# A change to a kernel

A Trainium2 kernel in raw Bass. Each change is traced through the code before it is run; then its result is given, and at the end why.

## The kernel

This version passes the check below. Parts that the changes do not touch are left out, as marked.

~~~python
from contextlib import ExitStack
import numpy as np
import concourse.bass as bass
from concourse import mybir
F32 = mybir.dt.float32
F32R = mybir.dt.float32r
I32, U32 = mybir.dt.int32, mybir.dt.uint32
ALU = mybir.AluOpType
ACT = mybir.ActivationFunctionType
AX_X = mybir.AxisListType.X
P = 128
BATCH, SEQ, D = 4, 512, 256
SG = 2
KD = D // P
# ... lines 15 to 17 left out
NH2 = BATCH // SG
# ... lines 19 to 22 left out
NH, HP, NS = 64, 8, 128
NP = NH // 2
CL = 64
NC = SEQ // CL
# ... lines 27 to 38 left out
        self.sem, self.first, self.unit = ctx.enter_context(nc.semaphore(name)), 1 + ahead, unit
        every.append(self)
    def at(self, n):
        return n * self.unit + self.first
def split_matmul(e, dst, pairs, start, stop):
    n, c, ins = len(pairs) * 3, 0, None
    for (ah, al), (mh, ml) in pairs:
        for a, m in ((ah, mh), (al, mh), (ah, ml)):
            ins = e.matmul(dst, a, m, start=start and c == 0, stop=stop and c == n - 1,
# ... lines 48 to 50 left out
def build(nc, x_in, w_gu, w_down, w_router, w_att, w_x, w_z, w_dtl, w_dth, a_log, w_out, bias_in, norm_w_in,
          rank_in, ident_in, cst_in, out):
    with ExitStack() as ctx:
# ... lines 54 to 60 left out
        def sb_in(c):
            return lambda name, shape, dt=F32: c.enter_context(nc.sbuf_tensor(name, shape, dt))
# ... lines 63 to 82 left out
        before, every = sb("before", [P, P], F32R), sb("every", [P, P], F32R)
        col = sb("col", [P, 2])
        with ExitStack() as ffn_ctx:
# ... lines 86 to 92 left out
            idx = sb("idx", [P, NH2 * RT * TOPK], U32)
            w8 = sb("w8", [P, NH2 * RT, TOPK])
            owner = sb("owner", [1, NH2 * NBK], I32)
            xt = sb("xt", [P, NH2 * RT, D])
            yk = xt[:, 0:RT, :]
            rank_raw = xt[:, RT:, :].rearrange("p t d -> p (t d)")[:, 0:2 * P + 2]
            xg = [xh[:, :, :].bitcast(F32).rearrange("p k (b d) -> p (k b) d", d=D), xl[:, :, :].bitcast(F32).rearrange("p k (b d) -> p (k b) d", d=D),
                  sb("xg2", [P, 4, D])]
            slot, nth, fourth = (sb(n, [P, RT * TOPK]) for n in ("slot", "nth", "fourth"))
            wd = [sb(f"wd{i}", [NI, D]) for i in range(NWD)]
# ... lines 103 to 105 left out
            ys = [sb(f"ys{i}", [P, 4, D]) for i in range(NYS)]
            acc = [sb(f"acc{i}", [P, D]) for i in range(2)]
# ... lines 108 to 116 left out
        xd, yd = ([nc.dram_tensor(f"{n}{i}", [SLOTS, D], F32, kind="Internal").ap() for i in range(NH2)] for n in ("xd", "yd"))
        watt_dram = nc.dram_tensor("watt_dram", [NP, P, 2, ATW], F32R, kind="Internal").ap().bitcast(F32)
# ... lines 119 to 153 left out
        ones = one[:, :].to_broadcast([P, SEQ])
# ... lines 155 to 169 left out
        row_dram = nc.dram_tensor("row_dram", [NP, 2, ROWW], F32, kind="Internal").ap()
        rr_dram = [nc.dram_tensor(f"rr_dram{i}", [8, SEQ], F32, kind="Internal").ap() for i in range(2)]
        a_const, a_x = arr("a_const"), arr("a_x")
        a_wgu, a_out = arr("a_wgu"), arr("a_out")
        a_zf, a_sc = [arr(f"a_zf{i}") for i in range(NH2)], [soft(f"a_sc{i}") for i in range(NH2)]
# ... lines 175 to 199 left out
        def layernorm_pe(e, r, streams):
# ... lines 201 to 211 left out
            for r, x, xc, sq, xn, h, l, std, rstd, mb, vb in runs:
                e.wait_ge(e_rstd.sem, e_rstd.at(r + 1))
                for t in range(TT):
                    ins = e.matmul(mb[:, t * P:(t + 1) * P], rstd[:, t:t + 1].to_broadcast([P, P]), ident[:, :], start=True, stop=True)
# ... lines 216 to 253 left out
        def route_pe(e, g, h, r):
# ... lines 255 to 274 left out
            for t in range(RT - 1):
                n = RT - 1 - t
                e.matmul(rkb[:, (t + 1) * NE:].rearrange("p (t n) -> p t n", n=NE), every[:, :],
                         chosen[:, t, :].unsqueeze(1).to_broadcast([P, n, NE]), start=False, stop=t == RT - 2, skip_group_check=True)
# ... lines 279 to 290 left out
        def route_dve(e, g, h, r):
# ... lines 292 to 300 left out
            wide = lambda a: a[:, :].unsqueeze(2).to_broadcast([P, RT, NE])
            per_expert = lambda a: a[:, :].unsqueeze(1).to_broadcast([P, RT, NE])
# ... lines 303 to 323 left out
            step(e.tensor_tensor_scan(cumb[:, :], col[:, 1:2].to_broadcast([P, NE]), nblk[:, :], 0.0, ALU.mult, ALU.add))
# ... lines 325 to 353 left out
        def scatter_pool(e, g, t):
            h = g % NH2
            if t == 0:
                e.wait_ge(e_idx.sem, e_idx.at(g + 1))
                e.wait_ge(e_xt.sem, e_xt.at(4 * (g + 1)))
                e.wait_ge(a_zf[h].sem, a_zf[h].at(8))
            for k in range(TOPK):
                c = (h * RT + t) * TOPK + k
                if h == 1:
                    e.wait_ge(e_hh.sem, e_hh.at((g - 1) * NBK + (t * TOPK + k) * 7 // 4))
                e.indirect_dma_start(xd[h], bass.IndirectOffsetOnAxis(idx[:, c:c + 1], 0), xt[:, h * RT + t, :], None).then_inc(a_sc[h].sem, 16)
        def gather_pool(e, g, t):
            h = g % NH2
            if t == 0:
                for i in range(NYS):
                    e.wait_ge(a_ys[i].sem, a_ys[i].at((NBK // 4 * (g + 1) - i + NYS - 1) // NYS))
                e.wait_ge(a_sc[0].sem, a_sc[0].at(RT * TOPK * (g // NH2 + 1)))
# ... lines 371 to 374 left out
        def combine_dve(e, g, t, k):
            h, u = g % NH2, g * RT + t
            w = w8[:, h * RT + t, k:k + 1]
            e.wait_ge(a_yk[k].sem, a_yk[k].at(u + 1))
            if k == 0:
                if u >= 2:
                    e.wait_ge(e_aT.sem, e_aT.at(u - 1))
                e.tensor_scalar(acc[u % 2][:, :], yk[:, k, :], w, None, ALU.mult).then_inc(e_cm.sem, 1)
            else:
                e.wait_ge(e_cm.sem, e_cm.at(u * TOPK + k))
                e.scalar_tensor_tensor(acc[u % 2][:, :], yk[:, k, :], w, acc[u % 2][:, :], ALU.mult, ALU.add).then_inc(e_cm.sem, 1)
        def token_pe(e, g, t):
# ... lines 387 to 389 left out
            for m in range(KD):
                ins = e.transpose(aTb[:, m * P:(m + 1) * P], acc[u % 2][:, m * P:(m + 1) * P], ident[:, :])
            ins.then_inc(e_aT.sem, 1)
        def token_dve(e, g, t):
            u, s, c = g * RT + t, (g % NH2) * SG + t // TT, slice(t % TT * P, t % TT * P + P)
            e.wait_ge(e_aT.sem, e_aT.at(u + 1))
            e.tensor_tensor(xs[:, s, :, c], xs[:, s, :, c], aTb[:, 0:D].rearrange("p (m c) -> p m c", m=KD), ALU.add).then_inc(e_xo.sem, 1)
        LB = NH2 * NBK
        def blocks_pe(e, c):
# ... lines 399 to 402 left out
            def x_in_feature_rows(n):
# ... lines 404 to 408 left out
                for k in range(KD):
                    ins = e.transpose(xTb[n % 2][:, k * P:(k + 1) * P], xg[f % NXG][:, n % 4, k * P:(k + 1) * P], ident[:, :])
# ... lines 411 to 423 left out
            def down(n):
# ... lines 425 to 428 left out
                e.matmul(dnb[n % 2][:, 0:D], hT[n % 2][:, :], wd[n % NWD][:, :], start=True, stop=True).then_inc(e_dn.sem, 1)
            e.wait_ge(e_w8.sem, e_w8.at(NH2 * (c + 1)))
            e.wait_ge(e_xt.sem, e_xt.at(4 * NH2 * (c + 1)))
# ... lines 432 to 434 left out
            for n in range(LB + 2):
                if n + 1 < LB:
                    x_in_feature_rows(n + 1)
                if n < LB:
                    gate_up(n, v[n % 4])
                if 0 <= n - 1 < LB:
                    h_in_rows(n - 1)
                if n >= 2:
                    down(n - 2)
                if n % 4 == 3 and n + 1 < LB:
                    v = owners(n + 1)
                if n % 16 == 8 and n > NBK + 16:
                    token_pe(e, NH2 * c, (n - NBK) // 16 - 1)
            token_pe(e, NH2 * c, RT - 1)
        def blocks_act(e, c):
            B = c * LB
            def feature_rows(n):
                e.wait_ge(e_xgT.sem, e_xgT.at(B + n + 1))
                if B + n >= 2:
                    e.wait_ge(e_gu.sem, e_gu.at(B + n - 1))
                e.activation(xgT[n % 2][:, :, :].rearrange("p k c -> p (k c)"), xTb[n % 2][:, 0:D], ACT.Copy).then_inc(e_xe.sem, 1)
            feature_rows(0)
            for n in range(LB):
                if n + 1 < LB:
                    feature_rows(n + 1)
                e.wait_ge(e_gu.sem, e_gu.at(B + n + 1))
                if B + n >= 2:
                    e.wait_ge(e_hh.sem, e_hh.at(B + n - 1))
                e.activation(sg[n % 2][:, :], gub[n % 2][:, 0:NI], ACT.Silu).then_inc(e_sl.sem, 1)
        def blocks_dve(e, c):
            B = c * LB
            def hidden(n):
                e.wait_ge(e_sl.sem, e_sl.at(B + n + 1))
                if B + n >= 2:
                    e.wait_ge(e_hTm.sem, e_hTm.at(B + n - 1))
                e.tensor_tensor(hh[n % 2][:, :], sg[n % 2][:, :], gub[n % 2][:, NI:NI2], ALU.mult).then_inc(e_hh.sem, 1)
            def hidden_rows(n):
                e.wait_ge(e_hTm.sem, e_hTm.at(B + n + 1))
                if B + n >= 2:
                    e.wait_ge(e_dn.sem, e_dn.at(B + n - 1))
                e.tensor_copy(hT[n % 2][:, :], hTb[0:NI, 0:P]).then_inc(e_hT.sem, 1)
            def y_out(n):
                e.wait_ge(e_dn.sem, e_dn.at(B + n + 1))
                f = (B + n) // 4
                if n % 4 == 0:
                    e.wait_ge(a_ys[f % NYS].sem, a_ys[f % NYS].at(f // NYS))
                e.tensor_copy(ys[f % NYS][:, n % 4, :], dnb[n % 2][:, 0:D]).then_inc(e_ys.sem, 1)
            for n in range(LB + 2):
                if n < LB:
                    hidden(n)
                if 0 <= n - 1 < LB:
                    hidden_rows(n - 1)
                if n >= 2:
                    y_out(n - 2)
                t = (n - NBK - LATE) // 16
                if n >= NBK + LATE and n % 2 == 1 and n < LB:
                    combine_dve(e, NH2 * c, t, (n - LATE) % 16 // 2)
                if n % 16 == 10 and n > NBK + 16:
                    token_dve(e, NH2 * c, (n - NBK) // 16 - 1)
            for k in range(TOPK - LATE // 2, TOPK):
                combine_dve(e, NH2 * c, RT - 1, k)
            token_dve(e, NH2 * c, RT - 1)
        LATE = 4
        by_four = lambda a, m: a[4 * P * m:4 * P * (m + 1), :].rearrange("(p b) d -> p (b d)", b=4)
        def blocks_sp(e, c):
            B = c * LB
            def owners(n):
                e.load(sp_regs, owner[0:1, n:n + 4])
                return [e.snap(v, min_val=0, max_val=NE - 1) for v in sp_regs]
            def load_x(q):
                h, m, r = q // (NBK // 4), q % (NBK // 4), B // 4 + q
                if m == 0:
                    e.wait_ge(a_sc[h].sem, a_sc[h].at(RT * TOPK * (c + 1)))
                if r >= NXG:
                    e.wait_ge(e_xgT.sem, e_xgT.at(4 * (r - NXG + 1)))
                e.dma_start(xg[r % NXG][:, :, :].rearrange("p b d -> p (b d)"), by_four(xd[h], m)).then_inc(a_xg[r % NXG].sem, 16)
            def load_down(n, v):
                if B + n >= NWD:
                    e.wait_ge(e_dn.sem, e_dn.at(B + n - NWD + 1))
                e.dma_start(wd[n % NWD][:, :], w_down[bass.ds(v, 1), :, :].rearrange("a i d -> (a i) d")).then_inc(a_wd[n % NWD].sem, 16)
            def store_y(q):
# ... lines 516 to 522 stand in the diff
            load_down(1, v[1])
            if c == 0:
                e.wait_ge(e_w8.sem, e_w8.at(NH2))
            load_x(0)
            load_x(1)
            for n in range(LB + 4):
                if n + 2 < LB:
                    if n % 4 == 2:
                        v = owners(n + 2)
                    load_down(n + 2, v[(n + 2) % 4])
                if n % 4 == 2 and n >= 6:
# ... lines 534 to 539 stand in the diff
                        presplit_store_sp(e, q - 2)
                    if n % 16 == 6:
                        presplit_load_sp(e, q)
        def presplit_load_sp(e, q):
            for i in range(2):
                e.wait_ge(a_pst[i].sem, a_pst[i].at(q))
                e.dma_start(pw_raw[i][:, :], w_att[q + i]).then_inc(a_praw[i].sem, 16)
        def presplit_store_sp(e, q):
            for i in range(2):
                e.wait_ge(e_plo.sem, e_plo.at(q + i + 1))
                e.dma_start(watt_dram[q + i, :, 0], pw_hi[i][:, :].bitcast(F32)).then_inc(a_pst[i].sem, 16)
                e.dma_start(watt_dram[q + i, :, 1], pw_raw[i][:, :]).then_inc(a_pst[i].sem, 16)
        def presplit_pool(e, q):
            for i in range(2):
                e.wait_ge(a_praw[i].sem, a_praw[i].at(q // 2 + 1))
                e.wait_ge(a_pst[i].sem, a_pst[i].at(q))
                e.tensor_copy(pw_hi[i][:, :], pw_raw[i][:, :]).then_inc(e_phi.sem, 1)
                e.wait_ge(e_phi.sem, e_phi.at(q + i + 1))
                e.tensor_tensor(pw_raw[i][:, :].bitcast(F32R), pw_raw[i][:, :], pw_hi[i][:, :].bitcast(F32), ALU.subtract).then_inc(e_plo.sem, 1)
        def ffn_pe(e, c, r):
            with e.Fori(0, NH2) as h:
                route_pe(e, h + NH2 * c, h, h * SG + r)
            blocks_pe(e, c)
            for t in range(RT):
                token_pe(e, NH2 * c + 1, t)
        def ffn_act(e, c, r):
            with e.Fori(0, NH2) as h:
                route_act(e, h + NH2 * c, h, h * SG + r)
            blocks_act(e, c)
        def ffn_dve(e, c, r):
            with e.Fori(0, NH2) as h:
                route_dve(e, h + NH2 * c, h, h * SG + r)
            blocks_dve(e, c)
            for t in range(RT):
                for k in range(TOPK):
                    combine_dve(e, NH2 * c + 1, t, k)
                token_dve(e, NH2 * c + 1, t)
        def ffn_pool(e, c):
# ... lines 578 to 586 stand in the diff
                    presplit_pool(e, NP // 2 + 2 * t)
            for t in range(RT):
                gather_pool(e, NH2 * c + 1, t)
        def ffn_sp(e, c):
# ... lines 591 to 609 stand in the diff
        a_wb, a_th = [arr(f"a_wb{i}") for i in range(2)], [arr(f"a_th{i}") for i in range(2)]
        a_aw, a_tw = arr("a_aw"), arr("a_tw")
        e_th, e_tu, e_cum = ev("e_th", 1), ev("e_tu"), ev("e_cum")
        e_rnd, e_nfr, e_afr, e_cs = ev("e_rnd"), ev("e_nfr"), ev("e_afr"), ev("e_cs")
        e_xb, e_xcc = ev("e_xb"), ev("e_xcc", 2)
        e_t, e_R, e_D, e_xw, e_xp = ev("e_t", 6), ev("e_R"), ev("e_D"), ev("e_xw"), ev("e_xp")
        e_G, e_M, e_bte, e_bt = ev("e_G"), ev("e_M", 1), ev("e_bte"), ev("e_bt", 4)
        e_S, e_sm, e_H, e_Y, e_yev = ev("e_S", 1), ev("e_sm"), ev("e_H", 2), ev("e_Y", 3), ev("e_yev")
        e_pj, e_X, e_sqs, e_ssm, e_sr = ev("e_pj", 4), ev("e_X", 2), ev("e_sqs", 2), ev("e_ssm", 2), ev("e_sr")
        e_rl, e_p1, e_p2, e_p3, e_p4, e_p5, e_pc = (ev(n) for n in "e_rl e_p1 e_p2 e_p3 e_p4 e_p5 e_pc".split())
        e_z, e_sz, e_yT, e_gt, e_o = (ev(n) for n in "e_z e_sz e_yT e_gt e_o".split())
        W = [bank[4], bank[5], bank[6], bank[7]]
        XBANK = [bank[0], bank[1]]
        SSB, YB = bank[2], bank[3]
        pair_w = lambda w, i, k: [w[:, hl, (i * KD + k) * P:(i * KD + k + 1) * P] for hl in range(2)]
        xpair = [(xh[:, k, :], xl[:, k, :]) for k in range(KD)]
        y4 = lambda a: a.rearrange("p (k h d) -> p k h d", k=NC, h=2 * UN)
        xbanks = [bank[3], W[3], W[0], W[1]]
        def prep_pe(e, b, r):
            def inner(t):
                for k in range(KD):
                    ins = e.matmul(xbanks[t][:, :], xn[:, k, t * P:(t + 1) * P], wx_sb[:, k, :], start=k == 0, stop=k == KD - 1)
                ins.then_inc(e_p2.sem, 1)
            e.wait_ge(a_aw.sem, a_aw.at(6 * (b + 1)))
            for k in range(KD):
                ins = e.matmul(W[0][0:NH, :], wdth_sb[:, k, :], xn[:, k, 0:SEQ], start=k == 0, stop=k == KD - 1)
            for s in range(2):
                for t in range(TT):
                    for k in range(KD):
                        ins = e.matmul(W[1 + s][:, t * P:(t + 1) * P], xn[:, k, t * P + s:(t + 1) * P + s], wdtl_sb[:, k, :],
                                       start=k == 0, stop=k == KD - 1)
            ins.then_inc(e_p1.sem, 1)
            e.wait_ge(e_xl.sem, e_xl.at(KD * (b + 1)))
            A_pe(e, b * NP, 0, b * (NP // 2) + 1)
            inner(0)
            inner(1)
            ss_pe(e, b * NP, 0)
            A_pe(e, b * NP + 1, 1, b * (NP // 2) + 1)
            e.wait_ge(e_pd.sem, e_pd.at(b * PREP_STEPS + 3))
            inner(2)
            inner(3)
            ss_pe(e, b * NP + 1, 1)
            e.wait_ge(e_p4.sem, e_p4.at(b + 1))
            e.nop(nofuse=True)
            for k in range(NC):
                ins = e.matmul(W[2][CL:P, k * CL:(k + 1) * CL], dect[:, k * CL:(k + 1) * CL], ident[0:NH, 0:NH],
                               start=True, stop=True)
            ins.then_inc(e_p5.sem, 1)
            A_pe(e, b * NP + 2, 2, b * (NP // 2) + 2)
        def prep_act(e, b):
            e.wait_ge(e_p1.sem, e_p1.at(b + 1))
            parts = ((sp_e[0:NH, 0, :], W[0][0:NH, :]), (tok(sp_e, 1), steps_of(0)), (tok(sp_e, 2), steps_of(1)))
            for s in range(2):
                ins = e.activation(lamk[:, s], tail_of(s), ACT.Sigmoid)
            ins.then_inc(e_p3.sem, 1)
            for o, i in parts:
                ins = e.activation(o, i, ACT.Abs)
            ins.then_inc(e_pc.sem, 1)
            A_act(e, b * NP, 0, [0])
            e.wait_ge(e_pc.sem, e_pc.at(6 * b + 1))
            e.activation(hm(sp_e), hm(sp_e), ACT.Exp, scale=-1.0)
            e.activation(tm(sp_e), tm(sp_e), ACT.Exp, scale=-1.0).then_inc(e_pc.sem, 1)
            e.activation(neg_a[:, :], neg_a[:, :], ACT.Exp).then_inc(e_pc.sem, 1)
            A_act(e, b * NP, 0, [1])
            e.wait_ge(e_pc.sem, e_pc.at(6 * b + 3))
            e.activation(neg_a[:, :], neg_a[:, :], ACT.Copy, scale=-1.0).then_inc(e_pc.sem, 1)
            e.wait_ge(e_pu.sem, e_pu.at(b + 1))
            e.activation(hm(sp_l), hm(sp_u), ACT.Ln)
            e.activation(tm(sp_l), tm(sp_u), ACT.Ln).then_inc(e_pc.sem, 1)
            A_act(e, b * NP, 0, [2, 3])
            e.wait_ge(e_pc.sem, e_pc.at(6 * b + 5))
            e.wait_ge(e_p6.sem, e_p6.at(b + 1))
            e.activation(alpha, dth, ACT.Exp, scale=neg_a[:, 0:1]).then_inc(e_pc.sem, 1)
            A_act(e, b * NP + 1, 1, [0, 1])
            A_act(e, b * NP + 1, 1, [2, 3])
            e.wait_ge(e_p5.sem, e_p5.at(b + 1))
            src = W[2][CL:P, :].rearrange("p (k a q) -> p k q a", k=NC, a=2)
            e.activation(decay_t[CL:P, :, :, :], src, ACT.Copy).then_inc(e_p3.sem, 1)
        PREP_STEPS = 10
        e_pd, e_pu, e_p6 = ev("e_pd"), ev("e_pu"), ev("e_p6")
# ... lines 690 to 694 left out
        def prep_dve(e, b):
# ... lines 696 to 730 left out
            e.tensor_copy(end_rows[:, :, 1:NC], ends.unsqueeze(1).to_broadcast([NH, 32, NC - 1])).then_inc(e_p4.sem, 1)
# ... lines 732 to 738 left out
            wide = lambda a, t: a[:, t, :].unsqueeze(2).to_broadcast([P, NH, HP])
            for t in range(TT):
                e.wait_ge(e_p2.sem, e_p2.at(TT * b + t + 1))
                src = xbanks[t][:, :].rearrange("p (n d) -> p n d", n=NH)
                e.tensor_tensor(x1[:, :, t, :], src, wide(coef, t), ALU.mult)
                ins = e.tensor_tensor(x2[:, :, t, :], src, wide(gam, t), ALU.mult)
# ... lines 745 to 749 left out
        def attn_load_sp(e, b):
# ... lines 751 to 753 left out
            for dst, src in ((wx_sb, w_x), (wdtl_sb, w_dtl), (wdth_sb, w_dth),
                             (bias, bias_in), (norm_w, norm_w_in), (neg_a, a_log)):
                e.dma_start(dst[:], src).then_inc(a_aw.sem, 16)
# ... lines 757 to 761 left out
        def prep_sp(e, b):
            e.wait_ge(e_p4.sem, e_p4.at(b + 1))
            e.nop(nofuse=True)
            for a in range(2):
# ... lines 766 to 768 left out
                for kp in range(2):
                    dst = row_dram[:, kp, SEQ + a * (SEQ // 2):SEQ + (a + 1) * (SEQ // 2)]
                    s4 = hrow[r, SEQ:2 * SEQ].rearrange("p (t k c) -> p t k c", t=TT, k=2)
                    e.dma_start(dst.rearrange("q (t c) -> q t c", t=TT), s4[:, :, kp, :]).then_inc(a_roww.sem, 16)
# ... lines 773 to 778 left out
        def row_sp(e, dst, q, cols, sem):
            for a in range(2):
                src = row_dram[q] if isinstance(q, int) else row_dram[bass.ds(q, 1)].rearrange("a r w -> (a r) w")
                half = slice(CL * a, CL * a + CL)
                e.dma_start(dst[half, :], src[a:a + 1, cols].to_broadcast([CL, cols.stop - cols.start])).then_inc(sem, 16)
# ... lines 784 to 817 left out
        def A_pe(e, m, j, cnt, parts=range(4)):
            if parts[0] == 0:
                e.wait_ge(a_wb[j % 2].sem, a_wb[j % 2].at(cnt))
            for i in parts:
# ... lines 822 to 835 left out
        def A_act(e, m, j, parts=range(4)):
            if parts[0] == 0:
                e.wait_ge(e_t.sem, e_t.at(2 * (m - 3)))
            for i in parts:
# ... lines 840 to 860 left out
        def R_sp(e, gm, par, cnt):
# ... lines 862 to 873 left out
            for a in range(2):
                src = rr_dram[par].rearrange("(g a) t -> a g t", a=2)[a:a + 1]
                e.dma_start(rr_bc[par][CL * a:CL * a + CL, :, :], src.to_broadcast([CL, 4, SEQ])).then_inc(a_rr[par].sem, 16)
        def F_dve1(e, n, j, cnt):
# ... lines 878 to 881 left out
            for ty, dst in ((0, e_xb), (1, e_xcc)):
                r = rr_bc[par][:, (j % 2) * 2 + ty, :]
                both = xbc[j][:, 2 * ty:2 * ty + 2, :]
                e.tensor_tensor(both, both, r.unsqueeze(1).to_broadcast([P, 2, SEQ]), ALU.mult).then_inc(dst.sem, 1)
        def F_dve2(e, n, j, cnt):
# ... lines 887 to 893 left out
            dend = dk.rearrange("p (c w) -> p c w", w=CL)[:, :, CL - 1:CL].to_broadcast([P, 2 * TT, PW])
            e.scalar_tensor_tensor(xwp[p2][:, :].rearrange("p (c w) -> p c w", w=PW), dend, constant("last_row"),
                                             x1p[j][:, :].rearrange("p (c w) -> p c w", w=PW), ALU.add, ALU.mult).then_inc(e_xw.sem, 1)
        def F_dve3(e, n, j, q, types):
# ... lines 898 to 903 left out
            for ty in types:
                bias_of = lambda i: bias[:, bass.ds(q, 1) if not isinstance(q, int) else slice(q, q + 1), i:i + 1].rearrange("p a c -> p (a c)")
                for o, i in ((R, 2 * ty), (tmp, 2 * ty + 1)):
                    ins = e.scalar_tensor_tensor(o[:, 2 * ty:2 * ty + 2, :], X[:, i, :].unsqueeze(1).to_broadcast([P, 2, SEQ]),
# ... lines 908 to 917 left out
        def XP_act(e, n, j, q):
            e.wait_ge(e_Y.sem, e_Y.at(n - 3))
            for dst, src in ((x1p, x1), (x2p, x2)):
                v = src[:, bass.ds(2 * q, 2) if not isinstance(q, int) else slice(2 * q, 2 * q + 2), :, :]
                for k in range(2):
                    o = dst[j % 4][:, :].rearrange("p (c k d) -> p c k d", c=2 * TT, k=2)[:, :, k, :]
# ... lines 924 to 926 left out
        def K1_pe(e, p, j, with_F, with_T):
# ... lines 928 to 931 left out
            for a in range(2):
                dst, h = W[3 if a == 0 else 0], slice(CL * a, CL * a + CL)
                for k in range(NC):
                    o = dst[CL * (k % 2):CL * (k % 2) + CL, CL * (k // 2):CL * (k // 2) + CL]
# ... lines 936 to 1002 left out
        def Y_dve(e, p, q4, n, nfr_done):
# ... lines 1004 to 1008 left out
            dec = dec.rearrange("p k q a -> p k (q a)").unsqueeze(3).to_broadcast([CL, NC, 2 * UN, HP])
# ... lines 1010 to 1117 left out
        def turn_sp(e, b, it, first, last):
            N, Q, NB = b * NP + it * UN, it * UN, NP // UN
            for j in range(UN):
# ... lines 1121 to 1130 left out
                if not (last and j >= 1):
                    e.wait_ge(e_th.sem, e_th.at(n + 2))
                    e.nop(nofuse=True)
                    src = watt_dram[q + 3] if isinstance(q, int) else watt_dram[bass.ds(q + 3, 1)].rearrange("a p h w -> (a p) h w")
                    e.dma_start(th[(j + 1) % 2][:, :, :].bitcast(F32), src[:, :, BCW:]).then_inc(a_th[(j + 1) % 2].sem, 16)
                if not last:
                    e.wait_ge(e_pj.sem, e_pj.at(4 * (n + 3)))
                    e.nop(nofuse=True)
                    src = watt_dram[q + 4] if isinstance(q, int) else watt_dram[bass.ds(q + 4, 1)].rearrange("a p h w -> (a p) h w")
                    e.dma_start(wb[j % 2][:, :, :].bitcast(F32), src[:, :, 0:BCW]).then_inc(a_wb[j % 2].sem, 16)
# ... lines 1141 to 1227 left out
            e.wait_ge(e_sz.sem, e_sz.at(KI * (b + 1)))
            e.wait_ge(e_yev.sem, e_yev.at((b + 1) * (NP // UN)))
            for f in range(KI):
                for t in range(TT):
                    ins = e.transpose(bank[f][:, t * P:(t + 1) * P], ysb[:, t, f * P:(f + 1) * P], ident[:, :])
                ins.then_inc(e_yT.sem, 1)
            e.wait_ge(e_gt.sem, e_gt.at(KI * (b + 1)))
            for m in range(KD):
                for f in range(KI):
                    ins = e.matmul(bank[4 + m][:, :], wo_sb[:, f, m * P:(m + 1) * P], gated[:, f, :], start=f == 0, stop=f == KI - 1)
                ins.then_inc(e_o.sem, 1)
        def tail_dve(e, b, s):
            e.wait_ge(e_Y.sem, e_Y.at((b + 1) * NP))
            for f in range(KI):
                e.wait_ge(e_sz.sem, e_sz.at(KI * b + f + 1))
                e.wait_ge(e_yT.sem, e_yT.at(KI * b + f + 1))
                e.tensor_tensor(gated[:, f, :], silu_z[f], bank[f][:, :], ALU.mult).then_inc(e_gt.sem, 1)
            for m in range(KD):
                e.wait_ge(e_o.sem, e_o.at(KD * b + m + 1))
                e.tensor_tensor(stream(s)(m), stream(s)(m), bank[4 + m][:, :], ALU.add)
        NCONST = 4
        LNF = NH2 * SG
        seq_of = lambda a, n: a[n:n + 1, :, :, :].rearrange("a p k t -> (a p) k t")
        block = ctx.enter_context(nc.Block())
        def start_signals(e, n):
            for v in signals[n::5]:
                if v.first:
                    e.sem_inc(v.sem, v.first)
        @block.tensor
        def _(e):
            start_signals(e, 0)
            pe_regs.extend(e.alloc_register(f"pe_owner{i}") for i in range(4))
            e.wait_ge(a_const.sem, a_const.at(NCONST))
            e.wait_ge(e_init.sem, e_init.at(3))
            e.wait_ge(a_x.sem, a_x.at(BATCH))
            ffn_pe(e, 0, 0)
            end_phase(e, 0)
            with e.Fori(0, BATCH) as b:
                layernorm_pe(e, b + LNF, [stream(b)])
                e.wait_ge(e_xn.sem, e_xn.at(KD * (b + LNF + 1)))
                prep_pe(e, b, b + LNF)
                pairs_pe(e, b)
                tail_pe(e, b)
                end_phase(e, b + 1)
            ffn_pe(e, 1, LNF + BATCH)
            end_phase(e, BATCH + 1)
        @block.scalar
        def _(e):
            start_signals(e, 1)
            e.wait_ge(a_const.sem, a_const.at(NCONST))
            e.activation(before[:, :], rank_raw[:, 0:P], ACT.Copy)
            e.activation(every[:, :], rank_raw[:, P:2 * P], ACT.Copy)
            e.activation(col[:, :], rank_raw[:, 2 * P:], ACT.Copy).then_inc(e_init.sem, 1)
            e.wait_ge(e_init.sem, e_init.at(3))
            ffn_act(e, 0, 0)
            end_phase(e, 0)
            with e.Fori(0, BATCH) as b:
                layernorm_act(e, b + LNF, [stream(b)], b)
                prep_act(e, b)
                pairs_act(e, b)
                end_phase(e, b + 1)
            ffn_act(e, 1, LNF + BATCH)
            end_phase(e, BATCH + 1)
        @block.gpsimd
        def _(e):
            start_signals(e, 2)
            e.memset(mean_w[:, :], 1.0 / D)
            e.memset(xn[:, :, SEQ:], 0.0)
            e.memset(eps_nm[:, :], EPS_NORM)
            e.memset(magic[:, :], MAGIC)
            e.memset(half_pi[:, :], float(np.pi / 2))
            e.memset(eps_ln[:, :], EPS_LN).then_inc(e_init.sem, 1)
            ffn_pool(e, 0)
            end_phase(e, 0)
            with e.Fori(0, BATCH) as b:
                pairs_pool(e, b)
                end_phase(e, b + 1)
            ffn_pool(e, 1)
            end_phase(e, BATCH + 1)
        @block.vector
# ... lines 1308 to 1313 stand in the diff
            end_phase(e, 0)
            with e.Fori(0, BATCH) as b:
                layernorm_dve(e, b + LNF, [stream(b)], b)
                e.wait_ge(a_aw.sem, a_aw.at(6 * (b + 1)))
                prep_dve(e, b)
                pairs_dve(e, b)
                tail_dve(e, b, b)
                end_phase(e, b + 1)
            ffn_dve(e, 1, LNF + BATCH)
            end_phase(e, BATCH + 1)
        @block.sync
        def _(e):
            start_signals(e, 4)
            sp_regs.extend(e.alloc_register(f"sp_owner{i}") for i in range(4))
            e.dma_start(rank_raw[:, :], rank_in).then_inc(a_const.sem, 16)
            e.dma_start(ident[:, :], ident_in).then_inc(a_const.sem, 16)
            e.dma_start(wr_sb[:, :, :], w_router).then_inc(a_const.sem, 16)
            e.dma_start(cst[:, :], cst_in).then_inc(a_const.sem, 16)
# ... lines 1332 to 1338 stand in the diff
                attn_load_sp(e, b)
                early_sp(e, b)
                prep_sp(e, b)
                pairs_sp(e, b)
                end_phase(e, b + 1)
            ffn_sp(e, 1)
            for s in range(BATCH):
                e.wait_ge(e_xo.sem, e_xo.at(NH2 * RT + (s // SG * SG + SG) * TT))
                e.dma_start(seq_of(out, s), xs[:, s]).then_inc(a_out.sem, 16)
            e.wait_ge(a_out.sem, a_out.at(BATCH))
            end_phase(e, BATCH + 1)
def feature_major(w):
    return np.ascontiguousarray(w.reshape(-1, P, w.shape[1]).transpose(1, 0, 2))
def arrays_of(a):
    x = a["L0_attn_x"].transpose(0, 2, 1).reshape(BATCH, KD, P, SEQ).transpose(0, 2, 1, 3)
    gate_up = np.concatenate([a["L0_ffn_Wg"], a["L0_ffn_Wu"]], axis=2)
    p = np.arange(P)
    rank = np.concatenate([p[:, None] < p[None], np.ones((P, P)), p[:, None], np.ones((P, 1))], axis=1).astype(np.float32)
    def tiles(w, eo):
        w = w.reshape(NP, 2, -1, eo, D).transpose(0, 3, 4, 1, 2).reshape(NP, eo, KD, P, P)
        return w.transpose(0, 3, 1, 2, 4)
    bc = np.concatenate([tiles(a["L0_attn_WB"], 2), tiles(a["L0_attn_WC"], 2)], axis=2).reshape(NP, P, BCW)
    th = tiles(a["L0_attn_Wth"], 1).reshape(NP, P, THW)
    per_row = lambda v: v.reshape(NP, 2, NS // 2, 2).transpose(1, 2, 0, 3).reshape(P, NP, 2)
    bias = np.concatenate([per_row(a["L0_attn_B_bias"]), per_row(a["L0_attn_C_bias"])], axis=2)
    nw = np.concatenate([np.tile(a[w].reshape(NS // 2, 2), (2, 1)) for w in ("L0_attn_Bn_w", "L0_attn_Cn_w")], axis=1)
    by_parity = lambda v: v.reshape(NP, 2, -1).transpose(1, 0, 2).reshape(NH, -1)
    t = np.arange(SEQ) % CL
    shift = (t[None] == p[:, None] % CL + 1).astype(np.float32)
    diag = (t[None] == p[:, None] % CL).astype(np.float32)
    last = (p % CL == CL - 1).astype(np.float32)[:, None]
    head = (p[:, None, None, None, None] // CL == np.arange(2)[None, None, :, None, None]) * np.ones((P, 2, 2, HP, NC - 1))
    chunk = (p[:, None, None, None] // CL == np.arange(2)[None, None, :, None]) * np.ones((P, 2 * TT, 2, HP))
    one_hot = np.zeros((P, P + 6))
    one_hot[p, 6 + p // CL] = 1.0
    cst = np.concatenate([v.reshape(P, -1) for v in (shift, diag, last, head, chunk, one_hot)], axis=1)
    arrays = {
        "x_in": x,
        "w_gu": gate_up.reshape(NE, KD, P, NI2).transpose(2, 0, 1, 3),
        "w_down": a["L0_ffn_Wd"],
        "w_router": feature_major(a["L0_ffn_Wr"].T),
        "w_att": np.concatenate([bc, th], axis=2),
        "w_x": feature_major(a["L0_attn_Wx"].T),
        "w_z": feature_major(a["L0_attn_Wz"].T),
        "w_dtl": feature_major(np.concatenate([a["L0_attn_Wdt"], a["L0_attn_Wlam"]]).T),
        "w_dth": feature_major(by_parity(a["L0_attn_Wdt"]).T),
        "a_log": by_parity(a["L0_attn_A_log"]),
        "w_out": feature_major(a["L0_attn_Wout"].T),
        "bias_in": bias,
        "norm_w_in": nw,
        "rank_in": rank,
        "ident_in": np.eye(P, dtype=np.float32),
        "cst_in": cst.astype(np.float32),
    }
    return {k: np.ascontiguousarray(v) for k, v in arrays.items()}
def kernel(**inputs):
    import concourse.bacc as bacc
    from concourse.bass_utils import run_bass_kernel_spmd
    arrays = arrays_of({k: np.asarray(v) for k, v in inputs.items()})
    nc = bacc.Bacc("TRN2", target_bir_lowering=False, num_devices=1)
    args = [nc.dram_tensor(n, v.shape, mybir.dt.from_np(v.dtype), kind="ExternalInput").ap() for n, v in arrays.items()]
    out = nc.dram_tensor("out_x", (BATCH, P, KD, SEQ), F32, kind="ExternalOutput").ap()
    build(nc, *args, out)
    r = run_bass_kernel_spmd(nc, [arrays], core_ids=[0])
    got = r.results[0]["out_x"]
    return np.ascontiguousarray(got.transpose(0, 3, 2, 1).reshape(BATCH, SEQ, D))
~~~

## The check

Each version is built for the chip and then run in the instruction-level simulator with its race detector on. The run must end, and the outputs must be finite and agree with the reference within bounds. A version can fail by a data race, a semaphore race, a deadlock, NaN or inf, wrong values, a read of memory that it has not written, or a refusal by the build. The simulator fills memory that was never written with NaN and refuses most reads of bytes that still belong to an earlier tile.

## Change 1, to the kernel above

~~~diff
--- before.py
+++ after.py
@@ -516,7 +516,6 @@
                 h, m, r = q // (NBK // 4), q % (NBK // 4), B // 4 + q
                 e.wait_ge(e_ys.sem, e_ys.at(4 * (r + 1)))
                 e.dma_start(by_four(yd[h], m), ys[r % NYS][:, :, :].rearrange("p b d -> p (b d)")).then_inc(a_ys[r % NYS].sem, 16)
-            e.wait_ge(a_zf[1].sem, a_zf[1].at(8))
             e.wait_ge(e_owner.sem, e_owner.at(NH2 * (c + 1)))
             v = owners(0)
             load_down(0, v[0])
@@ -534,6 +533,8 @@
                     store_y(n // 4 - 1)
                 if n % 4 == 0 and n + 8 < LB:
                     load_x(n // 4 + 2)
+                if c == 0 and n % 4 == 1 and n < 32:
+                    zero_fill_sp(e, 1, acc[0][:, :], [n // 4])
                 if c == 0 and n < LB:
                     q = n // 16 * 2
                     if n % 16 == 2 and q > 0:
@@ -578,9 +579,9 @@
             for t in range(RT):
                 scatter_pool(e, NH2 * c, t)
             for t in range(RT):
-                scatter_pool(e, NH2 * c + 1, t)
                 if c == 0:
                     presplit_pool(e, 2 * t)
+                scatter_pool(e, NH2 * c + 1, t)
             for t in range(RT):
                 gather_pool(e, NH2 * c, t)
                 if c == 0:
@@ -591,19 +592,18 @@
             for i in range(4):
                 n = slice(i * NE // 4, (i + 1) * NE // 4)
                 e.dma_start(wgu[:, n], w_gu[:, n]).then_inc(a_wgu.sem, 16)
-            if c == 0:
-                zero_fill_sp(e, 1, 1)
             blocks_sp(e, c)
             if c == 0:
                 presplit_store_sp(e, NP - 2)
                 for i in range(2):
                     e.wait_ge(a_pst[i].sem, a_pst[i].at(NP))
-        def zero_fill_sp(e, h, w):
+        def zero_fill_sp(e, h, zeros, parts):
             n = SLOTS // P // 8
-            for i in range(8):
+            w = zeros.shape[1]
+            for i in parts:
                 dst = xd[h].rearrange("(p b) d -> p (b d)", p=P)[:, i * n * D:(i + 1) * n * D]
-                src = xg[2][:, 0:w, :].rearrange("p a d -> p (a d)").unsqueeze(1).to_broadcast([P, n // w, w * D])
-                e.dma_start(dst.rearrange("p (b d) -> p b d", d=w * D), src).then_inc(a_zf[h].sem, 16)
+                src = zeros.unsqueeze(1).to_broadcast([P, n * D // w, w])
+                e.dma_start(dst.rearrange("p (b d) -> p b d", d=w), src).then_inc(a_zf[h].sem, 16)
         a_r1, a_r2, a_roww = arr("a_r1"), arr("a_r2"), arr("a_roww")
         a_rr = [arr(f"a_rr{i}") for i in range(2)]
         a_dt, a_al, a_end = [arr(f"a_dt{i}") for i in range(2)], [arr(f"a_al{i}") for i in range(2)], [arr(f"a_end{i}") for i in range(4)]
@@ -1308,6 +1308,7 @@
         def _(e):
             start_signals(e, 3)
             e.memset(xg[2][:, :, :], 0.0)
+            e.memset(acc[0][:, :], 0.0)
             e.memset(top[:, :, :], 0.0).then_inc(e_init.sem, 1)
             e.wait_ge(e_init.sem, e_init.at(3))
             ffn_dve(e, 0, 0)
@@ -1332,7 +1333,7 @@
             for s in range(BATCH):
                 e.dma_start(xs[:, s], seq_of(x_in, s)).then_inc(a_x.sem, 16)
             e.wait_ge(e_init.sem, e_init.at(3))
-            zero_fill_sp(e, 0, 4)
+            zero_fill_sp(e, 0, xg[2][:, :, :].rearrange("p a d -> p (a d)"), range(8))
             ffn_sp(e, 0)
             end_phase(e, 0)
             with e.Fori(0, BATCH) as b:
~~~

### Trace

1. The diff, hunk by hunk.
 - `blocks_sp`: removes SP's wait on `a_zf[1]` at 8.
 - SP block loop: with c == 0, adds `zero_fill_sp(e, 1, acc[0][:, :], [n // 4])` at n % 4 == 1, n < 32. It reads `acc[0]`, writes `xd[1]`, increments `a_zf[1]`.
 - `ffn_pool`: `presplit_pool(e, 2 * t)` now precedes `scatter_pool` of half 1.
 - `ffn_sp`: drops the early zero fill of half 1. `zero_fill_sp` takes a 2-D source and a list of parts.
 - Vector start: adds a memset of `acc[0]`.
 - Sync start: the half-0 fill passes flattened `xg[2]` and `range(8)`.

2. Sizes. SEQ 512 and SG 2 give 1024 tokens per half, so RT = 8. The combine index `(n - LATE) % 16 // 2` gives TOPK = 8. Its tile index must reach 7 within n < 2·NBK, which fits NBK = 128 and SLOTS = 16384. These are inferred, since the definitions are left out. In the fill n = 16384/128/8 = 16, so each part covers 16·256 = 4096 floats per partition. For half 0, w = 1024 and the source is [128, 4, 1024], as before. For half 1, w = 256 and the source is [128, 16, 256], matching `dst` viewed as [128, 16, 256]. Part 7 ends at 8·4096 = 32768 = 128·256, the whole row. Both shapes agree. A source may repeat in a DMA, and the destination names each element once.

3. Count of fills. n = 1, 5, ..., 29 gives parts 0 to 7, once each. `a_zf[1].at(8)` therefore needs all eight, and no partial count is waited on, so DMAs sharing the semaphore cannot satisfy it early. In c = 1 the guard skips the fill and the value remains, so `at(8)` passes.

4. Who writes `acc[0]` before the first fill? `e.memset(acc[0][:, :], 0.0)` stands before the memset of `top`, whose completion increments `e_init`. SP waits `e_init.at(3)` before any fill. The increment is on a later instruction of the same engine; the Trainium skill states that ScalarE and VectorE queues are strict FIFO (PSUM page) and that a held or drained pipeline separates ops, while warning that a drain alone is not a visibility fence. Here the fill is issued from SP after the later op has completed and signalled, and after routing and four scatter-dependent loads besides. DVE itself completes dozens of semaphore-waited ops in `route_dve` before `e_owner` reaches 2, which SP also awaits. The zeros are in place.

5. Could `combine_dve` overwrite `acc[0]` while a fill still reads it? The first write is g = 0, t = 0, k = 0, at n = 133 on the DVE. It waits `a_yk[0].at(1)`, the half-0 gather's semaphore. Gathers are issued on Pool after the loop that calls `scatter_pool(e, 1, 0)`, whose t == 0 branch has `e.wait_ge(a_zf[h].sem, a_zf[h].at(8))` with h = 1. So chain: all eight fills complete, Pool passes, gather issues, gather completes, DVE writes. The body of the gather is partly left out, but `combine_dve` awaits it by name. That closes the overwrite.

6. The removed SP wait protected `xg[2]`, source of the old half-1 fill, against `load_x(2)`. That source is now `acc[0]`. The half-0 fill still reads `xg[2]`; `load_x(0)` waits `a_sc[0].at(64)`, and those scatters follow Pool's wait on `a_zf[0].at(8)`. `load_x(2)` comes at n = 0 on SP, later than `load_x(0)`. The overwrite stays ordered.

7. Is `xd[1]` ordered? Scatters into it follow `a_zf[1].at(8)`. Its first read is `load_x(32)` at n = 120, with `a_sc[1].at(64)` awaited. Padding slots therefore hold zeros, and data slots are written after the zeros.

8. Deadlock at the first trips. Pool, after half-0 scatters, enters `presplit_pool(0)` and waits `a_praw[i].at(1)`. SP issues that at n = 6 in `presplit_load_sp(0)`. Before it `store_y(0)` waits `e_ys.at(4)`, which needs half-0 blocks 0 to 3, with x loads 0 to 3 and down weights already issued; nothing of half 1's scatter. At n = 18 SP calls `presplit_store_sp(0)`, waiting `e_plo` at 1 and 2. Under the old Pool order, the scatter waiting for n = 29 would have stood in front and made a cycle. The new order puts `presplit_pool(0)` first, so both increments arrive. At n = 22 the next load waits `a_pst.at(2)`, given by the two stores per buffer at n = 18. SP reaches n = 29 and the fills release Pool.

9. Middle trip. At n = 34 SP waits `e_plo.at(3)` and `at(4)`, from `presplit_pool(2)`. Pool gets there after scatter (1, 0), whose largest pace wait is `e_hh.at(7*7//4)` = 12, already met. At n = 114 the store waits for `presplit_pool(12)`, behind scatter (1, 5), which needs `e_hh` at 47·7//4 = 82. SP has by then issued x loads through block 123, so no cycle.

10. Last trip. Scatter (1, 7) is now behind `presplit_pool(14)`, which needs `presplit_load_sp(14)` at n = 118. SP first blocks for all half-1 scatters in `load_x(32)` at n = 120. 118 precedes 120, by two trips. The load at 118 waits `a_pst.at(14)`, from the stores at n = 114. The final pace wait is `e_hh` at 63·7//4 = 110, while `store_y(28)` at n = 118 already needed `e_ys` 116. Pool finishes the scatters and `load_x(32)` proceeds.

11. Could running `presplit_pool(0)` before scatter (1, 0) lose an order, since that scatter awaited `e_idx` and `e_xt` of half 1? The declarations of `pw_hi` and `pw_raw` are left out. The load at n = 6 follows `e_ys.at(4)`, an increment the DVE makes in `blocks_dve` after both `route_dve` trips; the PE's blocks also follow `e_w8.at(2)` and `e_xt.at(8)`. Routing is finished on that path, so the order survives.

12. Later gathers: `presplit_pool(16)` needs SP n = 134, and gather (0, 0) precedes it on Pool. It needs `store_y(31)` at n = 130 with `e_ys.at(128)`, made by the DVE at its n = 129, before the combine at 133. This tail keeps its order.

13. Weighing. No fault followed. The riskiest access is the late DMA read of `acc[0]`, closed by the scatter's `a_zf[h].at(8)` wait ahead of every gather; the tightest count is 118 against 120 on SP. Residual doubt lies in left-out lines that might use `acc[0]` in routing. The forecast is a pass.

Verdict before the run: it passes the check (chance of passing: 88 in 100).

### Result

The version passed the check. It also gave the right result on a Trainium2 chip.

## Why change 1 passed

A near version deadlocked:

~~~text
DeadlockException: Deadlock detected!
simulate(): machine quiescent with 6 timeline(s) still parked — deadlock:
  Core 0: SP waits for PL, PL waits for SP.
  The program has branches, so an instruction said to be still to come may never run.
  Core 0: SP is stuck at I-31187 (DMACopy, kernel.py:551): e_plo (Sem166) is 1 and must be >= 2. PL I-21727 (TensorTensor, kernel.py:559) would add 1, but comes 20 instructions after I-21691, where PL is stuck; 31 more instructions would add to it.
[cut]
~~~

From that version to this one:

~~~diff
--- before.py
+++ after.py
@@ -580,7 +580,7 @@
                 scatter_pool(e, NH2 * c, t)
             for t in range(RT):
-                scatter_pool(e, NH2 * c + 1, t)
                 if c == 0:
                     presplit_pool(e, 2 * t)
+                scatter_pool(e, NH2 * c + 1, t)
             for t in range(RT):
                 gather_pool(e, NH2 * c, t)
~~~

The risk is a circular wait between SP and Pool. In `ffn_pool` the line `presplit_pool(e, 2 * t)` now stands before `scatter_pool(e, NH2 * c + 1, t)`.

The half-1 zero fills are issued by SP at n = 1, 5, ..., 29, and scatter (1, 0) waits for all eight through `e.wait_ge(a_zf[h].sem, a_zf[h].at(8))`. At n = 18 only five are issued, and SP enters `presplit_store_sp(e, 0)`, which waits `e_plo.at(1)`. `at` adds the starting 1, so the semaphore must reach 2. With the new order Pool runs `presplit_pool(e, 0)` first, SP gets past n = 18 and issues the fills of n = 21, 25 and 29.

The near version puts the scatter first. Its message has SP at a DMACopy with `e_plo` at 1, needing 2. The TensorTensor that would add 1 lies 20 instructions beyond Pool's stop, and 31 more would add to it: 32 in all, two from each of the 16 `presplit_pool` calls. Pool's stop is likely the `a_zf[1]` wait, as the message does not print its semaphore. The rule, from code and message: in-order instructions behind a blocked wait cannot supply what the other side needs.

`acc[0]` as zero source is safe from the combine, because every gather follows that same Pool wait.

The trace in hindsight. Step 8 decided it: it named the cycle of the old order, and the near run shows it. Step 4 is false in "four scatter-dependent loads besides": before the fill at n = 1, SP has issued three x loads, `load_x(0)`, `load_x(1)` and `load_x(2)`; `load_x(3)` comes at n = 4. Its closing is unaffected. Step 2 rests on inferred sizes, step 4 on unprinted `route_dve` lines, step 5 partly on the unprinted gather body, and step 11 on undeclared `pw_hi` and `pw_raw`. The simulator's pass settles, for this run, that no race or stale data arises from these; the chip run gave right values. The counts 118 against 120 and `e_hh` 110 recount correctly.

To carry over. When DMA issues are spread over the trips of a loop on one engine and another engine waits for all of them, list every wait the issuing engine meets before the last issue, and check that each one that depends on the waiting engine, directly or through other engines, is supplied ahead of that engine's own wait.
